# A change to a kernel

A Trainium2 kernel in raw Bass. Each change is traced through the code before it is run; then its result is given, and at the end why.

## The inputs

The reference program's inputs, by name, type and shape:

~~~text
x: float32 [50000, 160]
src: int32 [50000]
dst: int32 [50000]
edge_attr_10: float32 [50000, 10]
edge_attr_4: float32 [50000, 4]
edge_attr_8: float32 [50000, 8]
node_vec1: float32 [50000, 1]
L0_gnn_W1_s: float32 [64, 64]
L0_gnn_W1_v: float32 [32, 32]
L0_gnn_fc_w1: float32 [8, 64]
L0_gnn_fc_b1: float32 [64]
L0_gnn_fc_w2: float32 [64, 192]
L0_gnn_fc_b2: float32 [192]
L0_gnn_W2_s: float32 [96, 96]
L0_gnn_W2_v: float32 [96, 32]
L0_gnn_Wsc_s: float32 [64, 96]
L0_gnn_Wsc_v: float32 [32, 32]
L1_gnn_W_si0: float32 [64, 64]
L1_gnn_W_si1: float32 [32, 32]
L1_gnn_W_l1_0: float32 [64, 64]
L1_gnn_W_l1_1: float32 [32, 32]
L1_gnn_W_l2_00: float32 [64, 64]
L1_gnn_W_l2_10: float32 [32, 64]
L1_gnn_W_l2_01: float32 [64, 32]
L1_gnn_W_l2_11: float32 [32, 32]
L1_gnn_W_fc1: float32 [10, 100]
L1_gnn_W_fc2: float32 [100, 192]
~~~

## The kernel

This version passes the check below. Parts that the changes do not touch are left out, as marked.

~~~python
from contextlib import ExitStack
import numpy as np
import concourse.bass as bass
from concourse import mybir
F32 = mybir.dt.float32
I32 = mybir.dt.int32
ALU = mybir.AluOpType
ACT = mybir.ActivationFunctionType
AX = mybir.AxisListType
N = 50000
E = 50000
P = 128
MUL0, MUL1 = 64, 32
VEC = 3 * MUL1
D = MUL0 + VEC
DA = D + 1
SW = MUL0 + MUL1
WN = 2 * MUL0 + 2 * MUL1
NT = 100
TILES = N // NT
PAIR = 2
NB = TILES // PAIR
RING = 4
ROW = 392
EP = P * ROW
CHUNKS = EP // P
LISTED = 512
TC = LISTED // P
EPS = 1e-5
PEEL = 7
LOOPS = (NB + 3 - PEEL - 5) // RING
LAST = PEEL + LOOPS * RING
class Turn:
    def __init__(self, n, m, uses, slot, half, tiles, serial):
        self.n, self.m, self.uses, self.slot, self.half, self.tiles, self.serial = n, m, uses, slot, half, tiles, serial
    def freed(self, depth):
        return self.n if self.serial else self.n - depth + 1
    def freed_m(self, depth):
        return self.m if self.serial else self.m - depth + 1
def main_turn(b, i=None):
    if i is None:
        if not 0 <= b < NB:
            return None
        return Turn(b, b, b // RING, b % RING, b % 2, PAIR, False)
    return Turn(i * RING + b, i * RING + b, i + b // RING, b % RING, b % 2, PAIR, False)
def run_steps(eng, step):
    for s in range(PEEL):
        step(lambda k: main_turn(s - k))
    with eng.Fori(0, LOOPS) as i:
        for j in range(RING):
            step(lambda k: main_turn(PEEL + j - k, i))
    for s in range(LAST, NB + 3):
        step(lambda k: main_turn(s - k))
def hold(eng, sem, count):
    if isinstance(count, int) and count <= 0:
        return
    eng.wait_ge(sem, count)
def wait_apart(eng, sem, count, passed):
    if isinstance(count, int) and count <= 0:
        return
    eng.wait_ge(sem, count)
    eng.sem_inc(passed, 1)
def build(nc, x, sd, dst_rows, dst_next, row_last, sh, ee, wts, out):
    xmid = nc.dram_tensor("xmid", [N, DA], F32, kind="Internal").ap()
    start_tab = nc.dram_tensor("start_tab", [1, LISTED], I32, kind="Internal").ap()
    long_tab = nc.dram_tensor("long_tab", [LISTED, 4], I32, kind="Internal").ap()
    long_num = nc.dram_tensor("long_num", [1, 1], I32, kind="Internal").ap()
    with ExitStack() as ctx:
        def sb(name, shape, dt=F32):
            return ctx.enter_context(nc.sbuf_tensor(name, shape, dt))
        def ps(name, shape, dt=F32):
            return ctx.enter_context(nc.psum_tensor(name, shape, dt))
        def sem(name):
            return ctx.enter_context(nc.semaphore(name))
# ... lines 75 to 78 left out
        w = {name: sb("w_" + name, list(ap.shape)) for name, ap in wts.items()}
        S1 = RING + 1
        win_i = sb("win_i", [P, S1, PAIR, 2], I32)
        win_f = sb("win_f", [P, S1, PAIR, 4])
        ee_sb = sb("ee_sb", [16, S1, PAIR, P])
        xg = sb("xg", [P, S1, PAIR, DA])
        xn = sb("xn", [P, S1, PAIR, DA])
        xo = sb("xo", [P, S1, PAIR, DA])
        st = sb("st", [P, 2, 2, PAIR, 6])
        mv = sb("mv", [P, 2, 2, PAIR, 2])
        ve = sb("ve", [P, 2, PAIR])
        rs = sb("rs", [P, 2, 2, PAIR])
        nmr = sb("nmr", [P, 2, PAIR])
        ra = sb("ra", [P, PAIR])
        he = sb("he", [P, 2, PAIR, D])
        hn = sb("hn", [P, 2, PAIR, DA])
        she = sb("she", [P, 2, PAIR, 4])
        hT = sb("hT", [SW, S1, PAIR, 4, P])
        hid = sb("hid", [P, 2, PAIR, P])
        xw_sb = sb("xw_sb", [P, 2, PAIR, D + WN])
        xs0 = sb("xs0", [P, 2, PAIR, D])
        pw = sb("pw", [P, PAIR, MUL0])
        qv = sb("qv", [P, PAIR, 3, MUL1])
        tv = sb("tv", [P, 2, PAIR, MUL1])
        msg = sb("msg", [P, 2, PAIR, 4, SW])
        drel = sb("drel", [P, PAIR])
        base = sb("base", [P, PAIR])
        base_i = sb("base_i", [P, 1], I32)
        sel = sb("sel", [P, 2, PAIR, NT])
        aggT = sb("aggT", [SW, 2, PAIR, 4, NT])
        fe = sb("fe", [P, 2, PAIR, 2 * SW + 1])
        hT_ps = ps("hT_ps", [P, PAIR, 4, P])
        hid_ps = ps("hid_ps", [P, 512])
# ... lines 112 to 118 left out
def setup(nc, ctx, sb, sem, v):
# ... lines 120 to 168 left out
    with nc.Block() as block:
        @block.sync
        def _(sp):
            sp.dma_start(last_i[:, :], row_last.partition_broadcast(P)).then_inc(s_tab, 16)
            sp.dma_start(d_i[:, 0, :], dst_rows).then_inc(s_tab, 16)
            sp.dma_start(d_i[:, 1, :], dst_next).then_inc(s_tab, 16)
            for name in w:
                sp.dma_start(w[name][:, :], wts[name]).then_inc(s_w, 16)
            sp.wait_ge(s_dflt, 1)
            sp.dma_start(long_tab[0:1, :], dflt[:, :]).then_inc(s_list, 16)
            sp.wait_ge(s_rec, 1)
            for k in range(TC):
                sp.dma_start(start_tab[:, k * P:(k + 1) * P].rearrange("a p -> p a"), rec_i[:, k, 1:2]).then_inc(s_list, 16)
            sp.dma_start(long_num, tot_i[0:1, :]).then_inc(s_list, 16)
            sp.wait_ge(s_list, 16 * (2 + TC))
            sp.wait_ge(s_scat, 16 * TC)
        @block.gpsimd
        def _(pool):
            pool.iota(iv[:, 0:P], pattern=[[1, P]], base=0, channel_multiplier=-1).then_inc(s_iota, 1)
            pool.iota(iv[:, P:P + NT], pattern=[[1, NT]], base=0, channel_multiplier=0).then_inc(s_iota, 1)
            pool.iota(step_i[:, :], pattern=[[P, CHUNKS]], base=0, channel_multiplier=0).then_inc(s_iota, 1)
            pool.iota(tile_i[:, :], pattern=[[P, TC]], base=0, channel_multiplier=1).then_inc(s_iota, 1)
            pool.memset(neghalf[:, :], -0.5)
            pool.memset(zeros[:, :], 0.0)
            pool.memset(xn[:, :, :, :], 0.0)
            pool.memset(hn[:, :, :, :], 0.0)
            pool.memset(fe[:, :, :, :], 0.0)
            pool.memset(ee_sb[:, :, :, :], 1.0)
            pool.memset(hid[:, :, :, :], 1.0)
            pool.memset(dflt[:, 0:2], 0)
            pool.memset(dflt[:, 2:3], 1)
            pool.memset(dflt[:, 3:4], 0).then_inc(s_dflt, 1)
            pool.wait_ge(s_full, 1)
            for k in range(2 * TC):
                pool.indirect_dma_start(out=found_i[:, k, :], out_offset=None, in_=dst_rows,
                                        in_offset=bass.IndirectOffsetOnAxis(ap=full_i[:, k:k + 1], axis=0)).then_inc(s_found, 16)
            pool.wait_ge(s_rec, 1)
            pool.wait_ge(s_list, 16 * (2 + TC))
            for k in range(TC):
                pool.indirect_dma_start(out=long_tab, out_offset=bass.IndirectOffsetOnAxis(ap=pos_i[:, k:k + 1], axis=0),
                                        in_=rec_i[:, k, :], in_offset=None,
                                        bounds_check=LISTED - 1, oob_is_err=False).then_inc(s_scat, 16)
        @block.vector
        def _(dve):
            count = [0]
            def link(ins):
                count[0] += 1
                ins.then_inc(s_vec, 1)
                dve.wait_ge(s_vec, count[0])
# ... lines 218 to 255 left out
            link(dve.tensor_scalar(ok[:, :], agg_ps[:, 0, 0:1], 0.0, None, ALU.is_equal))
            link(dve.tensor_scalar(low[:, :], low[:, :], ok[:, 0:1], None, ALU.mult))
            link(dve.tensor_tensor(num[:, :], low[:, TC:2 * TC], low[:, 0:TC], ALU.subtract))
            for k in range(TC):
                link(dve.tensor_scalar(scr[:, 0:CHUNKS], steps[:, :], num[:, k:k + 1], 0.0, ALU.is_lt, ALU.add,
                                       accum_out=chunks[:, k:k + 1]))
            link(dve.tensor_scalar(chunks[:, :], chunks[:, :], -float(CHUNKS), ok[:, 0:1], ALU.add, ALU.mult))
            link(dve.tensor_scalar(chunks[:, :], chunks[:, :], float(CHUNKS), None, ALU.add))
            link(dve.tensor_scalar(flag[:, :], chunks[:, :], 1.5, None, ALU.is_gt))
            link(dve.tensor_scalar(pos[:, :], bound[:, 0:TC], float(N) - 0.5, None, ALU.is_lt))
            dve.tensor_tensor(flag[:, :], flag[:, :], pos[:, :], ALU.mult).then_inc(s_cnt, 1)
            dve.wait_ge(s_pref, 1)
            link(dve.memset(run[:, 0:1], 0.0))
# ... lines 269 to 271 left out
            link(dve.tensor_scalar(pos[:, :], pos[:, :], -2.0 * LISTED, None, ALU.add))
            link(dve.tensor_tensor(pos[:, :], pos[:, :], flag[:, :], ALU.mult))
            link(dve.tensor_scalar(pos[:, :], pos[:, :], 2.0 * LISTED, None, ALU.add))
            dve.tensor_copy(pos_i[:, :], pos[:, :])
# ... lines 276 to 283 left out
        def _(pe):
            pe.wait_ge(s_vec, 3)
            pe.matmul(agg_ps[:, 0, 0:1], ones[:, :], bad[:, :], start=True, stop=True).then_inc(s_cnt, 1)
            pe.wait_ge(s_cnt, 2)
            pe.matmul(agg_ps[:, 1, 0:TC], upper[:, :], flag[:, :], start=True, stop=True)
            pe.matmul(agg_ps[:, 1, P:P + TC], ones[:, :], flag[:, :], start=True, stop=True).then_inc(s_pref, 1)
def one_layer(nc, lctx, layer, src_rows, dst_dram, v):
    w = {k[:-1]: t for k, t in v["w"].items() if k.endswith(str(layer))}
    ident, iota_n, neghalf, zeros = v["ident"], v["iota_n"], v["neghalf"], v["zeros"]
    win_i, win_f, ee_sb, xg, xn, xo = v["win_i"], v["win_f"], v["ee_sb"], v["xg"], v["xn"], v["xo"]
    st, mv, ve, rs, nmr, ra, he, hn, she = v["st"], v["mv"], v["ve"], v["rs"], v["nmr"], v["ra"], v["he"], v["hn"], v["she"]
    hT, hid, xw_sb, xs0, pw, qv, tv, msg = v["hT"], v["hid"], v["xw_sb"], v["xs0"], v["pw"], v["qv"], v["tv"], v["msg"]
    drel, base, base_i, sel, aggT, fe = v["drel"], v["base"], v["base_i"], v["sel"], v["aggT"], v["fe"]
    hT_ps, hid_ps, xw_ps, agg_ps, out_ps = v["hT_ps"], v["hid_ps"], v["xw_ps"], v["agg_ps"], v["out_ps"]
# ... lines 298 to 302 left out
    khid = hidden + (1 if first else 0)
    S1 = RING + 1
    outw = SW if first else MUL0
    def sem(name):
        return lctx.enter_context(nc.semaphore(f"{name}{layer}"))
    win_in = [sem(f"win_in{k}_") for k in range(S1)]
    ee_in = [sem(f"ee_in{k}_") for k in range(S1)]
    xn_in = [sem(f"xn_in{k}_") for k in range(S1)]
    xg_in = [sem(f"xg_in{k}_") for k in range(S1)]
    stored = [sem(f"stored{k}_") for k in range(S1)]
    raw_stats = sem("raw_stats")
    mv_ready = sem("mv_ready")
    ve_ready = sem("ve_ready")
    rs_ready = sem("rs_ready")
    he_ready = sem("he_ready")
    nmr_ready = sem("nmr_ready")
    ra_ready = sem("ra_ready")
    she_ready = sem("she_ready")
    hn_ready = sem("hn_ready")
    xo_ready = sem("xo_ready")
    hT_done = sem("hT_done")
    hT_copied = sem("hT_copied")
    hid_done = sem("hid_done")
    hid_ready = sem("hid_ready")
    xw_done = sem("xw_done")
    xw_copied = sem("xw_copied")
    xs0_ready = sem("xs0_ready")
    pw_ready = sem("pw_ready")
    qv_ready = sem("qv_ready")
    tv_ready = sem("tv_ready")
    msg_dve = sem("msg_dve")
    msg_pool = sem("msg_pool")
    base_set = sem("base_set")
    drel_ready = sem("drel_ready")
    sel_ready = sem("sel_ready")
    agg_done = sem("agg_done")
    agg_closed = sem("agg_closed")
    aggT_copied = sem("aggT_copied")
    out_done = sem("out_done")
    gates_ready = sem("gates_ready")
    gated_ready = sem("gated_ready")
    rows_ready = sem("rows_ready")
    base_in = sem("base_in")
    passed = sem("passed")
    def second_pass(eng, load, chunk, finish):
        q = eng.alloc_register(f"chunks_before{layer}")
        eng.reg_mov(q, 0)
        n_long = eng.value_load(long_num, min_val=1, max_val=TILES)
        with eng.Fori(0, n_long) as f:
            n_chunks = eng.value_load(long_tab[bass.ds(f, 1), 2:3], min_val=1, max_val=CHUNKS)
            record = load(f)
            with eng.Fori(0, n_chunks) as j:
                before = eng.snap(q, min_val=0, max_val=TILES * CHUNKS)
                chunk(Turn(before + NB, f + NB, before, RING, 0, 1, True), record, j)
                eng.reg_add(q, q, 1)
            done = eng.snap(q, min_val=1, max_val=TILES * CHUNKS)
            finish(Turn(done + (NB - 1), f + NB, done, RING, 0, 1, True), record, f)
    with nc.Block() as block:
        @block.sync
        def _(sp):
            def load_tile(t, j, start):
                sp.dma_start(win_i[:, t.slot, j, :], sd[bass.ds(start, P), :]).then_inc(win_in[t.slot], 16)
                sp.dma_start(win_f[:, t.slot, j, :], sh[bass.ds(start, P), :]).then_inc(win_in[t.slot], 16)
                sp.dma_start(ee_sb[0:nfeat, t.slot, j, :], ee[:, bass.ds(start, P)]).then_inc(ee_in[t.slot], 16)
            def load_waits(t):
                hold(sp, sel_ready, t.freed(RING))
                hold(sp, she_ready, t.freed(RING))
                hold(sp, hid_done, t.freed(RING))
                hold(sp, xo_ready, t.freed(RING))
            def step(T):
                t = T(-2)
                if t:
                    starts = [sp.value_load(start_tab[:, bass.ds(t.n * PAIR + j, 1)], min_val=0, max_val=EP - P)
                              for j in range(PAIR)]
                    load_waits(t)
                    for j in range(PAIR):
                        load_tile(t, j, starts[j])
                    rows = src_rows[bass.ds(t.n * (PAIR * NT), PAIR * NT), :].rearrange("(j p) c -> p j c", p=NT)
                    sp.dma_start(xn[0:NT, t.slot, :, :], rows).then_inc(xn_in[t.slot], 16)
                t = T(3)
                if t:
                    sp.wait_ge(rows_ready, t.m + 1)
                    cols = dst_dram.shape[1]
                    rows = dst_dram[bass.ds(t.n * (PAIR * NT), PAIR * NT), :].rearrange("(j p) c -> p j c", p=NT)
                    sp.dma_start(rows, xo[0:NT, t.slot, :, 0:cols]).then_inc(stored[t.slot], 16)
            for s in (-2, -1):
                step(lambda k: main_turn(s - k))
            run_steps(sp, step)
            for k in range(RING):
                sp.wait_ge(stored[k], 16 * len(range(k, NB, RING)))
            edge = sp.alloc_register(f"edge{layer}")
            def load(f):
                tile = sp.value_load(long_tab[bass.ds(f, 1), 0:1], min_val=0, max_val=TILES - 1)
                start = sp.value_load(long_tab[bass.ds(f, 1), 1:2], min_val=0, max_val=EP - P)
                sp.reg_mov(edge, start)
                sp.wait_ge(sel_ready, NB)
                hold(sp, drel_ready, NB)
                sp.dma_start(base_i[:, :], long_tab[bass.ds(f, 1), 3:4].partition_broadcast(P)).then_inc(base_in, 16)
                return tile, start
            def chunk(t, record, j):
                tile, start = record
                sp.wait_ge(agg_done, t.n)
                load_waits(t)
                load_tile(t, 0, sp.snap(edge, min_val=0, max_val=EP - P))
                sp.reg_add(edge, edge, P)
                sp.dma_start(xn[0:NT, t.slot, 0, :], src_rows[bass.ds(tile * NT, NT), :]).then_inc(xn_in[t.slot], 16)
            def finish(t, record, f):
                sp.wait_ge(rows_ready, t.m + 1)
                cols = dst_dram.shape[1]
                sp.dma_start(dst_dram[bass.ds(record[0] * NT, NT), :], xo[0:NT, t.slot, 0, 0:cols]).then_inc(stored[RING], 16)
                wait_apart(sp, stored[RING], f * 16 + 16, passed)
            second_pass(sp, load, chunk, finish)
        @block.gpsimd
        def _(pool):
            def gather(t):
                wait_apart(pool, win_in[t.slot], (t.uses + 1) * (32 * t.tiles), passed)
                hold(pool, she_ready, t.freed(RING))
                wait_apart(pool, he_ready, t.freed(RING), passed)
                for j in range(t.tiles):
                    pool.indirect_dma_start(out=xg[:, t.slot, j, :], out_offset=None, in_=src_rows,
                                            in_offset=bass.IndirectOffsetOnAxis(ap=win_i[:, t.slot, j, 0:1], axis=0)
                                            ).then_inc(xg_in[t.slot], 16)
            def rstd(t):
                b = t.tiles
                hold(pool, nmr_ready, t.freed(2))
                hold(pool, she_ready, t.freed(2))
                wait_apart(pool, mv_ready, t.n + 1, passed)
                pool.tensor_scalar(ve[:, :, 0:b], mv[:, t.half, :, 0:b, 1], EPS, None, ALU.add).then_inc(ve_ready, 1)
                pool.wait_ge(ve_ready, t.n + 1)
                pool.tensor_tensor(rs[:, t.half, :, 0:b], ve[:, :, 0:b],
                                   neghalf[:, 0:2 * b].rearrange("p (a b) -> p a b", a=2), ALU.pow).then_inc(rs_ready, 1)
            def residual(t):
                b = t.tiles
                if not t.serial:
                    hold(pool, stored[t.slot], t.uses * 16)
                wait_apart(pool, hn_ready, t.n + 1, passed)
                o, a, h = xo[:, t.slot, 0:b, :], xn[:, t.slot, 0:b, :], hn[:, t.half, 0:b, :]
                ins = pool.tensor_tensor(o, a, h, ALU.add) if first else pool.tensor_copy(o, a)
                ins.then_inc(xo_ready, 1)
            def messages(t):
                b = t.tiles
                pool.wait_ge(xs0_ready, t.n + 1)
                pool.wait_ge(xw_copied, t.n + 1)
                hold(pool, agg_done, t.freed(2))
                for j in range(b):
                    pool.tensor_tensor(msg[:, t.half, j, 0, 0:MUL0], xs0[:, t.half, j, 0:MUL0], xw_sb[:, t.half, j, D:D + MUL0], ALU.mult)
                    ins = pool.tensor_tensor(msg[:, t.half, j, 1:4, MUL0:SW],
                                             xs0[:, t.half, j, MUL0:D].rearrange("p (c m) -> p c m", c=3),
                                             xw_sb[:, t.half, j, D + 2 * MUL0:D + 2 * MUL0 + MUL1].unsqueeze(1).to_broadcast([P, 3, MUL1]),
                                             ALU.mult)
                ins.then_inc(msg_pool, 1)
            def step(T):
                if t := T(0):
                    rstd(t)
                if t := T(-1):
                    gather(t)
                if t := T(1):
                    residual(t)
                    messages(t)
            step(lambda k: main_turn(-1 - k))
            run_steps(pool, step)
            def chunk(t, record, j):
                gather(t)
                rstd(t)
                residual(t)
                messages(t)
            second_pass(pool, lambda f: None, chunk, lambda t, r, f: None)
        @block.vector
        def _(dve):
            def stats(t):
                b = t.tiles
                dve.wait_ge(xg_in[t.slot], (t.uses + 1) * (16 * b))
                dve.wait_ge(xn_in[t.slot], (t.uses + 1) * 16)
                for k, rows in enumerate((xg, xn)):
                    for j in range(b):
                        ins = dve.bn_stats(st[:, t.half, k, j, :], rows[:, t.slot, j, 0:D])
                ins.then_inc(raw_stats, 1)
                hold(dve, rs_ready, t.freed(2))
                wait_apart(dve, raw_stats, t.n + 1, passed)
                for k in range(2):
                    for j in range(b):
                        ins = dve.bn_aggr(mv[:, t.half, k, j, :], st[:, t.half, k, j, :])
                ins.then_inc(mv_ready, 1)
                dve.wait_ge(mv_ready, t.n + 1)
                hold(dve, hT_done, t.freed(2))
                for j in range(b):
                    ins = dve.tensor_scalar(he[:, t.half, j, :], xg[:, t.slot, j, 0:D], mv[:, t.half, 0, j, 0:1], 0.0,
                                            ALU.subtract, ALU.max)
                ins.then_inc(he_ready, 1)
            def scales(t):
                b = t.tiles
                dve.wait_ge(rs_ready, t.n + 1)
                hold(dve, hn_ready, t.freed(2))
                dve.scalar_tensor_tensor(out=nmr[:, t.half, 0:b], in0=mv[:, t.half, 1, 0:b, 0], scalar=-1.0,
                                         in1=rs[:, t.half, 1, 0:b], op0=ALU.mult, op1=ALU.mult).then_inc(nmr_ready, 1)
                r = rs[:, t.half, 0, 0:b]
                if not first:
                    dve.tensor_tensor(ra[:, 0:b], r, xg[:, t.slot, 0:b, D], ALU.mult).then_inc(ra_ready, 1)
                    dve.wait_ge(ra_ready, t.n + 1)
                    r = ra[:, 0:b]
                hold(dve, xs0_ready, t.freed(2))
                dve.tensor_tensor(she[:, t.half, 0:b, :], win_f[:, t.slot, 0:b, :], r.unsqueeze(2).to_broadcast([P, b, 4]),
                                  ALU.mult).then_inc(she_ready, 1)
            def one_hot(t):
                b = t.tiles
                dve.wait_ge(base_set, t.m + 2 if t.serial else t.n + 1)
                dve.tensor_tensor(drel[:, 0:b], win_i[:, t.slot, 0:b, 1], base[:, 0:b], ALU.subtract).then_inc(drel_ready, 1)
                dve.wait_ge(drel_ready, t.n + 1)
                if not t.serial:
                    dve.tensor_scalar(base[:, :], base[:, :], float(PAIR * NT), None, ALU.add).then_inc(base_set, 1)
                hold(dve, agg_done, t.freed(2))
                for j in range(b):
                    ins = dve.tensor_scalar(sel[:, t.half, j, :], iota_n[:, :], drel[:, j:j + 1], None, ALU.is_equal)
                ins.then_inc(sel_ready, 1)
            def messages(t):
                b = t.tiles
                x_s = xw_sb[:, t.half, 0:b, 0:MUL0]
                x_v = xw_sb[:, t.half, 0:b, MUL0:D].rearrange("p j (c m) -> p j c m", c=3)
                dve.wait_ge(xw_copied, t.n + 1)
                dve.wait_ge(she_ready, t.n + 1)
                dve.tensor_tensor(pw[:, 0:b, :], x_s, xw_sb[:, t.half, 0:b, D + MUL0:D + 2 * MUL0], ALU.mult).then_inc(pw_ready, 1)
                for j in range(b):
                    ins = dve.tensor_tensor(qv[:, j, :, :], x_v[:, j], she[:, t.half, j, 1:4].unsqueeze(2).to_broadcast([P, 3, MUL1]), ALU.mult)
                ins.then_inc(qv_ready, 1)
                hold(dve, agg_done, t.freed(2))
                dve.wait_ge(pw_ready, t.n + 1)
                for j in range(b):
                    dve.tensor_tensor(msg[:, t.half, j, 1:4, 0:MUL0], pw[:, j, :].unsqueeze(1).to_broadcast([P, 3, MUL0]),
                                      she[:, t.half, j, 1:4].unsqueeze(2).to_broadcast([P, 3, MUL0]), ALU.mult)
                dve.wait_ge(qv_ready, t.n + 1)
                dve.tensor_tensor(tv[:, 0, 0:b, :], qv[:, 0:b, 0, :], qv[:, 0:b, 1, :], ALU.add).then_inc(tv_ready, 1)
                dve.wait_ge(tv_ready, t.n * 2 + 1)
                dve.tensor_tensor(tv[:, 1, 0:b, :], tv[:, 0, 0:b, :], qv[:, 0:b, 2, :], ALU.add).then_inc(tv_ready, 1)
                dve.wait_ge(tv_ready, t.n * 2 + 2)
                dve.tensor_tensor(msg[:, t.half, 0:b, 0, MUL0:SW], tv[:, 1, 0:b, :], xw_sb[:, t.half, 0:b, D + WN - MUL1:D + WN],
                                  ALU.mult).then_inc(msg_dve, 1)
            def new_rows(t):
                b = t.tiles
                if first:
                    g = fe[0:NT, t.half, 0:b, :]
                    dve.wait_ge(gates_ready, t.m + 1)
                    o = out_ps[0:NT, 0:b * 2 * SW].rearrange("p (j c) -> p j c", j=b)
                    for j in range(b):
                        ins = dve.tensor_tensor(g[:, j, SW:2 * SW].rearrange("p (c m) -> p c m", c=3),
                                                o[:, j, SW:2 * SW].rearrange("p (c m) -> p c m", c=3),
                                                g[:, j, 0:MUL1].unsqueeze(1).to_broadcast([NT, 3, MUL1]), ALU.mult)
                    ins.then_inc(gated_ready, 1)
                    dve.wait_ge(gated_ready, t.m + 1)
                    if not t.serial:
                        dve.wait_ge(xo_ready, t.n + 1)
                    dve.tensor_tensor(xo[0:NT, t.slot, 0:b, :], xo[0:NT, t.slot, 0:b, :], g[:, :, MUL1:2 * SW + 1],
                                      ALU.add).then_inc(rows_ready, 1)
                else:
                    dve.wait_ge(out_done, t.m + 1)
                    dve.wait_ge(xo_ready, t.n + 1)
                    for j in range(b):
                        ins = dve.scalar_tensor_tensor(out=xo[0:NT, t.slot, j, 0:D], in0=out_ps[0:NT, j * 2 * SW:j * 2 * SW + D],
                                                       scalar=xo[0:NT, t.slot, j, D:DA], in1=xo[0:NT, t.slot, j, 0:D],
                                                       op0=ALU.mult, op1=ALU.add)
                    ins.then_inc(rows_ready, 1)
            dve.memset(base[:, 0:1], 0.0)
            dve.memset(base[:, 1:2], float(NT)).then_inc(base_set, 1)
            def step(T):
                if t := T(0):
                    stats(t)
                if t := T(1):
                    one_hot(t)
                if t := T(0):
                    scales(t)
                if t := T(1):
                    messages(t)
                if t := T(3):
                    new_rows(t)
            run_steps(dve, step)
            def load(f):
                dve.wait_ge(base_in, f * 16 + 16)
                dve.tensor_copy(base[:, 0:1], base_i[:, :]).then_inc(base_set, 1)
            def chunk(t, record, j):
                stats(t)
                one_hot(t)
                scales(t)
                messages(t)
            second_pass(dve, load, chunk, lambda t, r, f: new_rows(t))
        @block.scalar
        def _(act):
            def hidden_act(t):
                b = t.tiles
                act.wait_ge(hid_done, t.n + 1)
                hold(act, xw_done, t.freed(2))
                act.activation(hid[0:hidden, t.half, 0:b, :], hid_ps[0:hidden, 0:b * P].rearrange("p (j e) -> p j e", j=b),
                               ACT.Silu if first else ACT.Relu).then_inc(hid_ready, 1)
            def node_h(t):
                act.wait_ge(nmr_ready, t.n + 1)
                hold(act, hT_done, t.freed(2))
                hold(act, xo_ready, t.freed(2))
                for j in range(t.tiles):
                    ins = act.activation(hn[:, t.half, j, 0:D], xn[:, t.slot, j, 0:D], ACT.Relu, bias=nmr[:, t.half, j:j + 1],
                                         scale=rs[:, t.half, 1, j:j + 1])
                ins.then_inc(hn_ready, 1)
            def copy_hT(t):
                b = t.tiles
                act.wait_ge(hT_done, t.n + 1)
                hold(act, out_done, t.freed_m(RING))
                hold(act, xw_done, t.freed(RING))
                act.copy(hT[:, t.slot, 0:b, :, :], hT_ps[0:SW, 0:b, :, :]).then_inc(hT_copied, 1)
            def copy_xw(t):
                b = t.tiles
                act.wait_ge(xw_done, t.n + 1)
                hold(act, msg_dve, t.freed(2))
                hold(act, msg_pool, t.freed(2))
                act.copy(xw_sb[:, t.half, 0:b, :], xw_ps[:, 0:b, 0:D + WN]).then_inc(xw_copied, 1)
                act.wait_ge(xw_copied, t.n + 1)
                act.wait_ge(she_ready, t.n + 1)
                for j in range(b):
                    ins = act.activation(xs0[:, t.half, j, :], xw_sb[:, t.half, j, 0:D], ACT.Copy, scale=she[:, t.half, j, 0:1])
                ins.then_inc(xs0_ready, 1)
            def copy_agg(t):
                b = t.tiles
                if t.serial:
                    act.wait_ge(agg_closed, t.m - (NB - 1))
                else:
                    act.wait_ge(agg_done, t.n + 1)
                hold(act, out_done, t.freed_m(2))
                act.copy(aggT[:, t.half, 0:b, :, :], agg_ps[0:SW, 0:b, 0:4 * NT].rearrange("p j (c n) -> p j c n", c=4)
                         ).then_inc(aggT_copied, 1)
            def gates(t):
                if not first:
                    return
                b = t.tiles
                act.wait_ge(out_done, t.m + 1)
                hold(act, rows_ready, t.freed_m(2))
                act.activation(fe[0:NT, t.half, 0:b, 0:SW], out_ps[0:NT, 0:b * 2 * SW].rearrange("p (j c) -> p j c", j=b)[:, :, 0:SW],
                               ACT.Silu).then_inc(gates_ready, 1)
            def step(T):
                if t := T(1):
                    copy_xw(t)
                if t := T(2):
                    copy_agg(t)
                if t := T(3):
                    gates(t)
                if t := T(0):
                    hidden_act(t)
                    node_h(t)
                    copy_hT(t)
            run_steps(act, step)
            def chunk(t, record, j):
                hidden_act(t)
                node_h(t)
                copy_hT(t)
                copy_xw(t)
            def finish(t, record, f):
                copy_agg(t)
                gates(t)
            second_pass(act, lambda f: None, chunk, finish)
        @block.tensor
        def _(pe):
            def transposes(t):
                hold(pe, hT_copied, t.freed(1))
                pe.wait_ge(he_ready, t.n + 1)
                for j in range(t.tiles):
                    pe.transpose(hT_ps[0:SW, j, 0, :], he[:, t.half, j, 0:SW], ident[:, :])
                    pe.transpose(hT_ps[0:SW, j, 1, :], he[:, t.half, j, MUL0:D], ident[:, :])
                pe.wait_ge(hn_ready, t.n + 1)
                for j in range(t.tiles):
                    pe.transpose(hT_ps[0:SW, j, 2, :], hn[:, t.half, j, 0:SW], ident[:, :])
                    ins = pe.transpose(hT_ps[0:SW, j, 3, :], hn[:, t.half, j, MUL0:D], ident[:, :])
                ins.then_inc(hT_done, 1)
            def radial(t):
                pe.wait_ge(ee_in[t.slot], (t.uses + 1) * (16 * t.tiles))
                hold(pe, hid_ready, t.freed(1))
                for j in range(t.tiles):
                    ins = pe.matmul(hid_ps[0:hidden, j * P:(j + 1) * P], w["fc1_"][:, :], ee_sb[0:krad, t.slot, j, :],
                                    start=True, stop=True)
                ins.then_inc(hid_done, 1)
            def edges(t):
                pe.wait_ge(hT_copied, t.n + 1)
                pe.wait_ge(hid_ready, t.n + 1)
                hold(pe, xw_copied, t.freed(1))
                for j in range(t.tiles):
                    pe.matmul(xw_ps[:, j, 0:MUL0], hT[0:MUL0, t.slot, j, 0, :], w["lin_s"][:, :], start=True, stop=True)
                    pe.matmul(xw_ps[:, j, MUL0:D], hT[:, t.slot, j, 1, :], w["lin_v"][:, :], start=True, stop=True)
                    ins = pe.matmul(xw_ps[:, j, D:D + WN], hid[0:khid, t.half, j, :], w["fc2_"][:, :], start=True, stop=True)
                ins.then_inc(xw_done, 1)
            def sums(t):
                pe.wait_ge(msg_dve, t.n + 1)
                pe.wait_ge(msg_pool, t.n + 1)
                pe.wait_ge(sel_ready, t.n + 1)
                if not t.serial:
                    hold(pe, aggT_copied, t.freed_m(1))
                for j in range(t.tiles):
                    for c in range(4):
                        ins = pe.matmul(agg_ps[0:SW, j, c * NT:(c + 1) * NT], msg[:, t.half, j, c, :], sel[:, t.half, j, :],
                                        start=not t.serial, stop=not t.serial, skip_group_check=t.serial)
                ins.then_inc(agg_done, 1)
            def outputs(t):
                pe.wait_ge(aggT_copied, t.m + 1)
                hold(pe, rows_ready, t.freed_m(1))
                for j in range(t.tiles):
                    o = j * 2 * SW
                    pe.matmul(out_ps[0:NT, o:o + outw], hT[0:MUL0, t.slot, j, 2, 0:NT], w["sc_s"][:, :], start=True, stop=True)
                    pe.matmul(out_ps[0:NT, o:o + outw], aggT[:, t.half, j, 0, :], w["out_s"][:, :],
                              start=False, stop=True, skip_group_check=True)
                    pe.matmul(out_ps[0:NT, o + outw:o + outw + VEC], hT[:, t.slot, j, 3, 0:NT], w["sc_v"][:, :],
                              start=False, stop=True, skip_group_check=True)
                    for c in range(3):
                        ins = pe.matmul(out_ps[0:NT, o + outw + c * MUL1:o + outw + (c + 1) * MUL1], aggT[:, t.half, j, 1 + c, :],
                                        w["out_v"][:, :], start=False, stop=True, skip_group_check=True)
                ins.then_inc(out_done, 1)
            def step(T):
                if t := T(1):
                    edges(t)
                if t := T(2):
                    sums(t)
                if t := T(3):
                    outputs(t)
                if t := T(0):
                    radial(t)
                    transposes(t)
            run_steps(pe, step)
            def load(f):
                pe.wait_ge(aggT_copied, f + NB)
                pe.matmul(agg_ps[0:SW, 0, 0:4 * NT], zeros[:, 0:SW], zeros[:, 0:4 * NT], start=True, stop=False, skip_group_check=True)
            def chunk(t, record, j):
                radial(t)
                transposes(t)
                edges(t)
                sums(t)
            def finish(t, record, f):
                pe.matmul(agg_ps[0:SW, 0, 0:4 * NT], zeros[:, 0:SW], zeros[:, 0:4 * NT], start=False, stop=True,
                          skip_group_check=True).then_inc(agg_closed, 1)
                outputs(t)
            second_pass(pe, load, chunk, finish)
def kernel(**inputs):
# ... lines 736 to 739 left out
    def rows(v):
        return v.reshape(-1, MUL1, 3).transpose(0, 2, 1).reshape(-1, VEC)
    xa = np.zeros((N, DA), np.float32)
    xa[:, :MUL0] = a["x"][:, :MUL0]
    xa[:, MUL0:D] = rows(a["x"][:, MUL0:])
    xa[:, D:] = a["node_vec1"]
    arrays["x"] = xa
# ... lines 747 to 763 left out
    def three(m):
        t = np.zeros((VEC, VEC), np.float32)
        for c in range(3):
            t[c * MUL1:(c + 1) * MUL1, c * MUL1:(c + 1) * MUL1] = m
        return t
    def gates_first(m):
        return np.concatenate([m[:, MUL0:SW], m[:, :MUL0]], axis=1)
    g0 = {k[7:]: v for k, v in a.items() if k.startswith("L0_gnn_")}
    g1 = {k[7:]: v for k, v in a.items() if k.startswith("L1_gnn_")}
# ... lines 773 to 787 left out
    ap = {k[3:]: nc.dram_tensor(k, v.shape, mybir.dt.from_np(v.dtype), kind="ExternalInput").ap() for k, v in arrays.items()}
    out = nc.dram_tensor("out", (N, D), F32, kind="ExternalOutput").ap()
# ... lines 790 to 793 left out
    res = np.zeros((N, D), np.float32)
    res[:, :MUL0] = got[:, :MUL0]
    res[:, MUL0:] = got[:, MUL0:].reshape(N, 3, MUL1).transpose(0, 2, 1).reshape(N, VEC)
    return res
~~~

## The check

Each version is built for the chip and then run in the instruction-level simulator with its race detector on. The run must end, and the outputs must be finite and agree with the reference within bounds. A version can fail by a data race, a semaphore race, a deadlock, NaN or inf, wrong values, a read of memory that it has not written, or a refusal by the build. The simulator fills memory that was never written with NaN and refuses most reads of bytes that still belong to an earlier tile.

## Change 1, to the kernel above

~~~diff
--- before.py
+++ after.py
@@ -20,15 +20,16 @@
 TILES = N // NT
 PAIR = 2
 NB = TILES // PAIR
-RING = 4
+RING = 6
 ROW = 392
 EP = P * ROW
 CHUNKS = EP // P
 LISTED = 512
 TC = LISTED // P
 EPS = 1e-5
-PEEL = 7
-LOOPS = (NB + 3 - PEEL - 5) // RING
+AHEAD, BEHIND = 2, 6
+PEEL = 8
+LOOPS = (NB - AHEAD - PEEL) // RING
 LAST = PEEL + LOOPS * RING
 class Turn:
     def __init__(self, n, m, uses, slot, half, tiles, serial):
@@ -49,7 +50,7 @@
     with eng.Fori(0, LOOPS) as i:
         for j in range(RING):
             step(lambda k: main_turn(PEEL + j - k, i))
-    for s in range(LAST, NB + 3):
+    for s in range(LAST, NB + BEHIND + 1):
         step(lambda k: main_turn(s - k))
 def hold(eng, sem, count):
     if isinstance(count, int) and count <= 0:
@@ -92,7 +93,7 @@
         ra = sb("ra", [P, PAIR])
         he = sb("he", [P, 2, PAIR, D])
         hn = sb("hn", [P, 2, PAIR, DA])
-        she = sb("she", [P, 2, PAIR, 4])
+        she = sb("she", [P, S1, PAIR, 4])
         hT = sb("hT", [SW, S1, PAIR, 4, P])
         hid = sb("hid", [P, 2, PAIR, P])
         xw_sb = sb("xw_sb", [P, 2, PAIR, D + WN])
@@ -330,8 +331,7 @@
     pw_ready = sem("pw_ready")
     qv_ready = sem("qv_ready")
     tv_ready = sem("tv_ready")
-    msg_dve = sem("msg_dve")
-    msg_pool = sem("msg_pool")
+    msg_ready = sem("msg_ready")
     base_set = sem("base_set")
     drel_ready = sem("drel_ready")
     sel_ready = sem("sel_ready")
@@ -379,7 +379,7 @@
                         load_tile(t, j, starts[j])
                     rows = src_rows[bass.ds(t.n * (PAIR * NT), PAIR * NT), :].rearrange("(j p) c -> p j c", p=NT)
                     sp.dma_start(xn[0:NT, t.slot, :, :], rows).then_inc(xn_in[t.slot], 16)
-                t = T(3)
+                t = T(6)
                 if t:
                     sp.wait_ge(rows_ready, t.m + 1)
                     cols = dst_dram.shape[1]
@@ -424,7 +424,7 @@
                                             ).then_inc(xg_in[t.slot], 16)
             def rstd(t):
                 b = t.tiles
-                hold(pool, nmr_ready, t.freed(2))
+                hold(pool, hn_ready, t.freed(2))
                 hold(pool, she_ready, t.freed(2))
                 wait_apart(pool, mv_ready, t.n + 1, passed)
                 pool.tensor_scalar(ve[:, :, 0:b], mv[:, t.half, :, 0:b, 1], EPS, None, ALU.add).then_inc(ve_ready, 1)
@@ -439,33 +439,19 @@
                 o, a, h = xo[:, t.slot, 0:b, :], xn[:, t.slot, 0:b, :], hn[:, t.half, 0:b, :]
                 ins = pool.tensor_tensor(o, a, h, ALU.add) if first else pool.tensor_copy(o, a)
                 ins.then_inc(xo_ready, 1)
-            def messages(t):
-                b = t.tiles
-                pool.wait_ge(xs0_ready, t.n + 1)
-                pool.wait_ge(xw_copied, t.n + 1)
-                hold(pool, agg_done, t.freed(2))
-                for j in range(b):
-                    pool.tensor_tensor(msg[:, t.half, j, 0, 0:MUL0], xs0[:, t.half, j, 0:MUL0], xw_sb[:, t.half, j, D:D + MUL0], ALU.mult)
-                    ins = pool.tensor_tensor(msg[:, t.half, j, 1:4, MUL0:SW],
-                                             xs0[:, t.half, j, MUL0:D].rearrange("p (c m) -> p c m", c=3),
-                                             xw_sb[:, t.half, j, D + 2 * MUL0:D + 2 * MUL0 + MUL1].unsqueeze(1).to_broadcast([P, 3, MUL1]),
-                                             ALU.mult)
-                ins.then_inc(msg_pool, 1)
             def step(T):
+                if t := T(2):
+                    residual(t)
+                if t := T(-1):
+                    gather(t)
                 if t := T(0):
                     rstd(t)
-                if t := T(-1):
-                    gather(t)
-                if t := T(1):
-                    residual(t)
-                    messages(t)
             step(lambda k: main_turn(-1 - k))
             run_steps(pool, step)
             def chunk(t, record, j):
                 gather(t)
                 rstd(t)
                 residual(t)
-                messages(t)
             second_pass(pool, lambda f: None, chunk, lambda t, r, f: None)
         @block.vector
         def _(dve):
@@ -500,8 +486,8 @@
                     dve.tensor_tensor(ra[:, 0:b], r, xg[:, t.slot, 0:b, D], ALU.mult).then_inc(ra_ready, 1)
                     dve.wait_ge(ra_ready, t.n + 1)
                     r = ra[:, 0:b]
-                hold(dve, xs0_ready, t.freed(2))
-                dve.tensor_tensor(she[:, t.half, 0:b, :], win_f[:, t.slot, 0:b, :], r.unsqueeze(2).to_broadcast([P, b, 4]),
+                hold(dve, xs0_ready, t.freed(RING))
+                dve.tensor_tensor(she[:, t.slot, 0:b, :], win_f[:, t.slot, 0:b, :], r.unsqueeze(2).to_broadcast([P, b, 4]),
                                   ALU.mult).then_inc(she_ready, 1)
             def one_hot(t):
                 b = t.tiles
@@ -520,36 +506,37 @@
                 x_v = xw_sb[:, t.half, 0:b, MUL0:D].rearrange("p j (c m) -> p j c m", c=3)
                 dve.wait_ge(xw_copied, t.n + 1)
                 dve.wait_ge(she_ready, t.n + 1)
-                dve.tensor_tensor(pw[:, 0:b, :], x_s, xw_sb[:, t.half, 0:b, D + MUL0:D + 2 * MUL0], ALU.mult).then_inc(pw_ready, 1)
-                for j in range(b):
-                    ins = dve.tensor_tensor(qv[:, j, :, :], x_v[:, j], she[:, t.half, j, 1:4].unsqueeze(2).to_broadcast([P, 3, MUL1]), ALU.mult)
-                ins.then_inc(qv_ready, 1)
+                x1 = xs0[:, t.half, 0:b, :]
+                wt = xw_sb[:, t.half, 0:b, D:D + WN]
+                e1 = she[:, t.slot, 0:b, 1:4].unsqueeze(3)
+                dve.tensor_tensor(pw[:, 0:b, :], x_s, wt[:, :, MUL0:2 * MUL0], ALU.mult).then_inc(pw_ready, 1)
+                dve.tensor_tensor(qv[:, 0:b, :, :], x_v, e1.to_broadcast([P, b, 3, MUL1]), ALU.mult).then_inc(qv_ready, 1)
                 hold(dve, agg_done, t.freed(2))
                 dve.wait_ge(pw_ready, t.n + 1)
-                for j in range(b):
-                    dve.tensor_tensor(msg[:, t.half, j, 1:4, 0:MUL0], pw[:, j, :].unsqueeze(1).to_broadcast([P, 3, MUL0]),
-                                      she[:, t.half, j, 1:4].unsqueeze(2).to_broadcast([P, 3, MUL0]), ALU.mult)
+                dve.tensor_tensor(msg[:, t.half, 0:b, 1:4, 0:MUL0], pw[:, 0:b, :].unsqueeze(2).to_broadcast([P, b, 3, MUL0]),
+                                  e1.to_broadcast([P, b, 3, MUL0]), ALU.mult)
                 dve.wait_ge(qv_ready, t.n + 1)
                 dve.tensor_tensor(tv[:, 0, 0:b, :], qv[:, 0:b, 0, :], qv[:, 0:b, 1, :], ALU.add).then_inc(tv_ready, 1)
+                dve.wait_ge(xs0_ready, t.n + 1)
+                dve.tensor_tensor(msg[:, t.half, 0:b, 0, 0:MUL0], x1[:, :, 0:MUL0], wt[:, :, 0:MUL0], ALU.mult)
                 dve.wait_ge(tv_ready, t.n * 2 + 1)
                 dve.tensor_tensor(tv[:, 1, 0:b, :], tv[:, 0, 0:b, :], qv[:, 0:b, 2, :], ALU.add).then_inc(tv_ready, 1)
+                dve.tensor_tensor(msg[:, t.half, 0:b, 1:4, MUL0:SW], x1[:, :, MUL0:D].rearrange("p j (c m) -> p j c m", c=3),
+                                  wt[:, :, 2 * MUL0:2 * MUL0 + MUL1].unsqueeze(2).to_broadcast([P, b, 3, MUL1]), ALU.mult)
                 dve.wait_ge(tv_ready, t.n * 2 + 2)
-                dve.tensor_tensor(msg[:, t.half, 0:b, 0, MUL0:SW], tv[:, 1, 0:b, :], xw_sb[:, t.half, 0:b, D + WN - MUL1:D + WN],
-                                  ALU.mult).then_inc(msg_dve, 1)
+                dve.tensor_tensor(msg[:, t.half, 0:b, 0, MUL0:SW], tv[:, 1, 0:b, :], wt[:, :, WN - MUL1:WN],
+                                  ALU.mult).then_inc(msg_ready, 1)
             def new_rows(t):
                 b = t.tiles
                 if first:
                     g = fe[0:NT, t.half, 0:b, :]
                     dve.wait_ge(gates_ready, t.m + 1)
                     o = out_ps[0:NT, 0:b * 2 * SW].rearrange("p (j c) -> p j c", j=b)
-                    for j in range(b):
-                        ins = dve.tensor_tensor(g[:, j, SW:2 * SW].rearrange("p (c m) -> p c m", c=3),
-                                                o[:, j, SW:2 * SW].rearrange("p (c m) -> p c m", c=3),
-                                                g[:, j, 0:MUL1].unsqueeze(1).to_broadcast([NT, 3, MUL1]), ALU.mult)
-                    ins.then_inc(gated_ready, 1)
+                    dve.tensor_tensor(g[:, :, SW:2 * SW].rearrange("p j (c m) -> p j c m", c=3),
+                                      o[:, :, SW:2 * SW].rearrange("p j (c m) -> p j c m", c=3),
+                                      g[:, :, 0:MUL1].unsqueeze(2).to_broadcast([NT, b, 3, MUL1]), ALU.mult).then_inc(gated_ready, 1)
                     dve.wait_ge(gated_ready, t.m + 1)
-                    if not t.serial:
-                        dve.wait_ge(xo_ready, t.n + 1)
+                    dve.wait_ge(xo_ready, t.n + 1)
                     dve.tensor_tensor(xo[0:NT, t.slot, 0:b, :], xo[0:NT, t.slot, 0:b, :], g[:, :, MUL1:2 * SW + 1],
                                       ALU.add).then_inc(rows_ready, 1)
                 else:
@@ -563,16 +550,16 @@
             dve.memset(base[:, 0:1], 0.0)
             dve.memset(base[:, 1:2], float(NT)).then_inc(base_set, 1)
             def step(T):
+                if t := T(6):
+                    new_rows(t)
+                if t := T(3):
+                    messages(t)
+                if t := T(1):
+                    scales(t)
+                if t := T(3):
+                    one_hot(t)
                 if t := T(0):
                     stats(t)
-                if t := T(1):
-                    one_hot(t)
-                if t := T(0):
-                    scales(t)
-                if t := T(1):
-                    messages(t)
-                if t := T(3):
-                    new_rows(t)
             run_steps(dve, step)
             def load(f):
                 dve.wait_ge(base_in, f * 16 + 16)
@@ -608,13 +595,12 @@
             def copy_xw(t):
                 b = t.tiles
                 act.wait_ge(xw_done, t.n + 1)
-                hold(act, msg_dve, t.freed(2))
-                hold(act, msg_pool, t.freed(2))
+                hold(act, msg_ready, t.freed(2))
                 act.copy(xw_sb[:, t.half, 0:b, :], xw_ps[:, 0:b, 0:D + WN]).then_inc(xw_copied, 1)
                 act.wait_ge(xw_copied, t.n + 1)
                 act.wait_ge(she_ready, t.n + 1)
                 for j in range(b):
-                    ins = act.activation(xs0[:, t.half, j, :], xw_sb[:, t.half, j, 0:D], ACT.Copy, scale=she[:, t.half, j, 0:1])
+                    ins = act.activation(xs0[:, t.half, j, :], xw_sb[:, t.half, j, 0:D], ACT.Copy, scale=she[:, t.slot, j, 0:1])
                 ins.then_inc(xs0_ready, 1)
             def copy_agg(t):
                 b = t.tiles
@@ -634,16 +620,18 @@
                 act.activation(fe[0:NT, t.half, 0:b, 0:SW], out_ps[0:NT, 0:b * 2 * SW].rearrange("p (j c) -> p j c", j=b)[:, :, 0:SW],
                                ACT.Silu).then_inc(gates_ready, 1)
             def step(T):
+                if t := T(2):
+                    copy_hT(t)
+                if t := T(4):
+                    copy_agg(t)
                 if t := T(1):
+                    node_h(t)
+                if t := T(5):
+                    gates(t)
+                if t := T(2):
                     copy_xw(t)
-                if t := T(2):
-                    copy_agg(t)
-                if t := T(3):
-                    gates(t)
-                if t := T(0):
+                if t := T(1):
                     hidden_act(t)
-                    node_h(t)
-                    copy_hT(t)
             run_steps(act, step)
             def chunk(t, record, j):
                 hidden_act(t)
@@ -684,8 +672,7 @@
                     ins = pe.matmul(xw_ps[:, j, D:D + WN], hid[0:khid, t.half, j, :], w["fc2_"][:, :], start=True, stop=True)
                 ins.then_inc(xw_done, 1)
             def sums(t):
-                pe.wait_ge(msg_dve, t.n + 1)
-                pe.wait_ge(msg_pool, t.n + 1)
+                pe.wait_ge(msg_ready, t.n + 1)
                 pe.wait_ge(sel_ready, t.n + 1)
                 if not t.serial:
                     hold(pe, aggT_copied, t.freed_m(1))
@@ -709,13 +696,13 @@
                                         w["out_v"][:, :], start=False, stop=True, skip_group_check=True)
                 ins.then_inc(out_done, 1)
             def step(T):
+                if t := T(4):
+                    sums(t)
+                if t := T(5):
+                    outputs(t)
+                if t := T(2):
+                    edges(t)
                 if t := T(1):
-                    edges(t)
-                if t := T(2):
-                    sums(t)
-                if t := T(3):
-                    outputs(t)
-                if t := T(0):
                     radial(t)
                     transposes(t)
             run_steps(pe, step)
~~~

### Trace

1. The hunks, in order.
- Constants: RING 4→6, PEEL 8, LOOPS = (250-2-8)//6 = 40, LAST = 248. `S1` becomes 7, so `win_i`, `win_f`, `ee_sb`, `xg`, `xn`, `xo`, `hT` and the five semaphore lists grow.
- The tail runs to NB+BEHIND.
- `she` goes from 2 halves to S1 slots.
- `msg_dve` and `msg_pool` become `msg_ready`.
- SP stores at T(6) instead of T(3).
- Pool: `rstd` holds on `hn_ready` instead of `nmr_ready`; `messages` is removed; the step is residual T(2), gather T(-1), rstd T(0).
- DVE: `she` is indexed by slot with hold depth RING; `messages` takes over Pool's products with wider patterns; `new_rows` uses one product and always waits on `xo_ready`; the step is new_rows T(6), messages T(3), scales T(1), one_hot T(3), stats T(0).
- ACT: `copy_xw` holds on `msg_ready`; the step is reordered.
- PE: `sums` waits on `msg_ready`; the step is sums T(4), outputs T(5), edges T(2), radial and transposes T(1).

2. Loop ranges. The peel covers s=0..7, the loop s=8..247, the tail s=248..256. In the loop b = 8+j-k with k from -2 to 6, so b is 2..15. The largest turn is s+2 = 249, the smallest s-6 = 2, so no range test is needed there. Store 249 comes at s=255; s=256 is empty. SP's steps -2 and -1 load 0 and 1, and Pool's extra step gathers 0. For n = 6i+b, slot b%6, half b%2 and uses i+b//6 agree with n. The final waits use `range(k, NB, RING)` for k 0..5. The counts close.

3. Space. One slot costs 16+32+32+1024+1288·3+4096 = 9064 bytes. Seven take 63448, and the other printed loop buffers about 35 KB. That is far from the roughly 208 KiB usable, though weights and some setup buffers are not all printed. The five lists hold 35 semaphores instead of 25, with roughly forty others in a layer; two layers would still be below the 256 on the core, of which some are reserved. PSUM shapes do not change.

4. Could the new order deadlock? Take step s.
- PE `sums(s-4)` needs messages and one_hot of s-4 (DVE step s-1) and copy_agg(s-5) (ACT step s-1).
- `outputs(s-5)` needs copy_agg(s-5) and new_rows(s-6), first in DVE step s, which needs gates(s-6) from ACT step s-1 and residual(s-6) from Pool step s-4.
- `edges(s-2)` needs copy_hT(s-2), first in ACT step s, and hidden_act(s-2) from ACT step s-1. copy_hT(s-2) needs only transposes(s-2) from PE step s-1 and older counts.
- `transposes(s-1)` needs node_h(s-1), which follows copy_agg(s-4) in ACT and needs scales(s-1) in DVE step s.
- scales(s-1) follows messages(s-3), which needs copy_xw(s-3) from ACT step s-1 and sums(s-5) from PE step s-1. It needs rstd(s-1) from Pool step s-1.

There is no way back to a later instruction.

5. The Pool and SP part. rstd(s) needs stats(s), in DVE step s, and node_h(s-2) from ACT step s-1. stats(s) needs gather(s) from Pool step s-1 and transposes(s-2) from PE step s-1. Gather(s+1) needs the load from SP step s-1. SP's load(s+2) holds on `sel_ready` s-3, meaning one_hot(s-4) in DVE step s-1; on `xo_ready` s-3, residual(s-4) in Pool step s-2; and on older she and hid. residual(s-2) needs store(s-8), issued in SP step s-2 after new_rows(s-8). At s=8, residual(6) waits for stored[0] ≥ 16, and store(0) was issued at s=6. The cycle question closes here.

6. Are ring slots reused too early? one_hot(n) now reads `win_i` at step n+3. Load n+6 overwrites that slot only after `sel_ready` n+1. `win_f` is guarded by `she_ready`, `ee_sb` by `hid_done`, `xn` by `xo_ready`, since residual is its last reader and itself waits on `hn_ready`. The gather DMA's own read of `win_i` is finished before stats passes `xg_in`, hence before `she_ready`. `xg` is overwritten after `she_ready` and `he_ready`. `hT` holds on both `out_done` and `xw_done` at depth 6.

7. node_h(n) reads `rs` and `nmr` at step n+1. rstd(n+2) holds on `hn_ready` n+1, and on `she_ready` n+1 for DVE's reads. nmr(n+2) also holds on `hn_ready` n+1. scales(n) reads mv[n%2] in step n+1; stats(n+1), behind it, writes the other half, and stats(n+2) writes it again only after waiting `raw_stats` n+3, an increment issued behind that read. `ve` is single: rstd(n) waits for mv_ready n+1, whose stats(n) is queued behind scales(n-1), which waited rs_ready n. `hn` is rewritten after `hT_done` n-1 and `xo_ready` n-1. The halves hold.

8. Is `she` still needed when rewritten? With scales at T(1) and messages at T(3), she(n+2) is written before messages(n+3), so two halves would be too few. Slot n%6 is rewritten by scales(n+6) at step n+7, after DVE's `tv_ready` waits in messages(n) have covered its own reads; ACT's reads are covered by `hold(dve, xs0_ready, t.freed(RING))`. Both readers use `t.slot`; serial slot 6 is inside S1=7.

9. Moved products. `xs0` now has its reader on DVE: it waits `xs0_ready` n+1 before the first x1 read, and ACT rewrites `xw_sb` and `xs0` only after `msg_ready` n-1. The increment sits on the last product. The Trainium skill's TensorE page calls ACT and DVE strict FIFO, so earlier products are not overtaken. `hold(dve, agg_done, t.freed(2))` precedes every msg write. The four regions, row 0 and rows 1:4 by columns 0:64 and 64:96, cover `msg` once. wt offsets 0, 64, 128 and 160 equal the old D-based ones. `pw`, `qv` and both `tv` stages keep their waits, at 2n+1 and 2n+2.

10. Operand shapes. The widest patterns are [128,2,3,64] and [100,2,3,32]: partitions and three free dims. The Trainium skill's page on DVE operands gives tensor_tensor three 3-D patterns, and partitions are not counted among them, so they fit. Each e1 is [P,b,3,1] broadcast on its last dim. In `new_rows` only `o` is PSUM, 384 fp32 in one bank. Its read waits `gates_ready`; the next outputs wait `rows_ready`, so neither PE nor ACT touches that bank meanwhile.

11. Second pass. `freed` is n, so n=250 waits for all main turns. Pool's chunk is gather, rstd, residual; no other engine waits for the removed Pool count. The added `xo_ready` wait at finish asks for done+250, which exactly the residuals so far supply. `base_set` asks m+2 = 252 at f=0: 1+250+1. xo slot 6 is protected by SP's wait on stored[RING] before the next load, which gates gather and therefore hn.

12. Semaphores. `msg_ready` has one producer, DVE. DMA counts per slot cannot run ahead, because the next load or gather of a slot waits behind the consumer. SP's value loads per loop body rise from 8 to 12; the Trainium skill does not say how many registers there are, so a small build risk stays. Build and kernel are partly left out.

13. No fault was found. The riskiest new access is node_h's late read of `rs` against Pool's rewrite, closed by `hold(pool, hn_ready, t.freed(2))`; next is `she`, closed by its seven slots. The forecast is that the version passes.

Verdict before the run: it passes the check (chance of passing: 88 in 100).

### Result

The version passed the check.

## Why change 1 passed

A near version failed with a data race:

~~~text
RaceCondition: Single-core race (core 0)
READ(xo) without proper synchronization with prior op WRITE(xo) which is Pool instruction #1286, but this READ is only synchronized with Pool instructions through #1285.
Prior Instruction I-1810 :  PL TensorTensor out=[dt.float32@xo_set+1932:[[2254, 128], [1, 161]]] in=[dt.float32@xn_set+1932:[[2254, 128], [1, 161]], dt.float32@hn_set:[[644, 128], [1, 161]]] op=AluOpType.add  update:S[xo_ready0]++1
[cut]
~~~

From that version to this one:

~~~diff
--- before.py
+++ after.py
@@ -537,6 +537,5 @@
                                       g[:, :, 0:MUL1].unsqueeze(2).to_broadcast([NT, b, 3, MUL1]), ALU.mult).then_inc(gated_ready, 1)
                     dve.wait_ge(gated_ready, t.m + 1)
-                    if not t.serial:
-                        dve.wait_ge(xo_ready, t.n + 1)
+                    dve.wait_ge(xo_ready, t.n + 1)
                     dve.tensor_tensor(xo[0:NT, t.slot, 0:b, :], xo[0:NT, t.slot, 0:b, :], g[:, :, MUL1:2 * SW + 1],
                                       ALU.add).then_inc(rows_ready, 1)
~~~

The place most easily broken is the second-pass `new_rows` of the first layer, where DVE adds into `xo` after Pool's `residual` wrote it.

In the passing kernel `if not t.serial:` could skip the `xo_ready` wait. Pool ran `messages(t)` after `residual(t)` and raised `msg_pool`. PE's `sums` waited for it, and the chain ran on through `agg_closed`, `out_done` and `gates_ready` to DVE. Change 1 moves those products to DVE. `msg_ready` says nothing of Pool's `residual`, and the newest Pool instruction that the chain then reaches is the one behind `rs_ready`, which comes before `residual`.

The near version kept the skip. Its message names the Pool add that writes `xo_set+1932` and updates `xo_ready0`. 1932 = 6·2·161 is slot 6, the serial slot, and 161 elements is one tile. The read was synchronised only through #1285 (likely the `rs` power), one short of the write, #1286. The reader is not named in the printed part; it is likely DVE's add in `new_rows`.

This version waits unconditionally: `dve.wait_ge(xo_ready, t.n + 1)`. With t.n = done + 249 it asks for done + 250, the residuals of 250 main turns and all serial chunks so far. The deciding rule is in the code and the message: a read of another engine's write, with no barrier between, needs a wait from which that write's completion follows, here on `xo_ready` and before change 1 through the later `msg_pool`. A chip run of either version: not run.

The trace in hindsight. The forecast was right. Step 11 decided it: the unconditional wait asks for done+250, exactly what the residuals supply. It checked only that the wait can be met, and never that losing Pool's `messages` made it necessary; "no other engine waits for the removed Pool count" misses the order that count carried.

Step 8 is false in "so two halves would be too few": DVE step n+3 runs messages(n) before scales(n+2), and messages(n) waits `xs0_ready` n+1 and also `tv_ready` 2n+1, raised behind its own reads of `she`, so both readers are done. Step 3 is false in "roughly forty others in a layer": 33 are printed.

Steps 3 and 12 leave unprinted weights, setup buffers and a register limit open; the result settles that the build fits, and the deadlock doubts for the simulator.

To carry over. When work is moved off an engine, list what its removed increment also ordered, such as earlier writes in that engine's queue, and check every conditional wait that was skipped because of it, the serial path included.
